# A change to a kernel

A Trainium2 kernel in raw Bass. Each change is traced through the code before it is run; then its result is given, and at the end why.

## The inputs

The reference program's inputs, by name, type and shape:

~~~text
x: float32 [16, 128, 256]
ctx_2048: float32 [16, 128, 256]
mask_BxS2_bf1: bool [16, 128]
mask_Bx1xSxS2_ff0: float32 [16, 1, 128, 128]
mask_BxS2_ik0: int32 [16, 128]
L0_xattn_ln1_w: float32 [256]
L0_xattn_ln1_b: float32 [256]
L0_xattn_q_w: float32 [256, 256]
L0_xattn_q_b: float32 [256]
L0_xattn_k_w: float32 [256, 256]
L0_xattn_k_b: float32 [256]
L0_xattn_v_w: float32 [256, 256]
L0_xattn_v_b: float32 [256]
L0_xattn_cproj_w: float32 [256, 256]
L0_xattn_cproj_b: float32 [256]
L0_xattn_ln2_w: float32 [256]
L0_xattn_ln2_b: float32 [256]
L0_xattn_fc_w: float32 [256, 1024]
L0_xattn_fc_b: float32 [1024]
L0_xattn_proj_w: float32 [1024, 256]
L0_xattn_proj_b: float32 [256]
L1_xattn_Wq: float32 [256, 256]
L1_xattn_bq: float32 [256]
L1_xattn_Wk: float32 [256, 64]
L1_xattn_bk: float32 [64]
L1_xattn_Wv: float32 [256, 64]
L1_xattn_bv: float32 [64]
L1_xattn_Wo: float32 [256, 256]
L1_xattn_bo: float32 [256]
L1_xattn_gamma: float32 [256]
L1_xattn_beta: float32 [256]
L2_xattn_q_w: float32 [256, 256]
L2_xattn_q_b: float32 [256]
L2_xattn_kv_w: float32 [256, 512]
L2_xattn_kv_b: float32 [512]
L2_xattn_out_w: float32 [256, 256]
L2_xattn_out_b: float32 [256]
L2_xattn_postnorm_w: float32 [256]
L2_xattn_mlp_w1: float32 [256, 1024]
L2_xattn_mlp_b1: float32 [1024]
L2_xattn_mlp_w2: float32 [1024, 256]
L2_xattn_mlp_b2: float32 [256]
L3_xattn_Wq: float32 [256, 256]
L3_xattn_Wk: float32 [256, 256]
L3_xattn_Wv: float32 [256, 256]
L3_xattn_Wo: float32 [256, 256]
L3_xattn_ln_gamma: float32 [256]
L3_xattn_ln_beta: float32 [256]
L3_xattn_gate: float32 [1]
~~~

## The kernel

This version passes the check below. Parts that the changes do not touch are left out, as marked.

~~~python
from contextlib import ExitStack
import numpy as np
import concourse.bass as bass
from concourse import mybir
B = 16
T = 128
D = 256
DT = D // 128
INNER = 4 * D
FT = INNER // 128
G = 2
GT = G * T
# ... lines 13 to 19 left out
class Layer:
    def __init__(self, name, heads, head, kv_heads, key_tiles, unit, scale, eps, ln_x=False, ln_c=False,
# ... lines 22 to 32 left out
        for key, tiles, width in [("q", DT, D), ("k", DT, self.kc), ("v", DT, self.kc), ("o", DT, D)] + (
                [("f", DT, INNER), ("m", FT, D)] if mlp else []):
            self.place[key] = (first, tiles, width)
            first += tiles * width
# ... lines 37 to 49 left out
VECTORS = {
# ... lines 51 to 60 left out
def chunks_of(layer):
    found = []
    shapes = dict(q=(D, D), k=(D, layer.kc), v=(D, layer.kc), kv=(D, 2 * layer.kc), o=(D, D), f=(D, INNER),
                  m=(INNER, D))
    for key in MATRICES[layer.name]:
        tall, broad = shapes[key]
        for tile in range(tall // 128):
            for c0 in range(0, broad, 512):
                found.append((layer.name, key, tile, c0, min(512, broad - c0)))
    return found
# ... lines 71 to 77 left out
def side_work(i):
# ... lines 79 to 81 left out
    if real(x) and (layer_of(x).ln_x or layer_of(x).ln_c):
        work.append((("SX", x), 0.0))
    if real(w):
        work += [(("V", w, k), 1.45 if layer_of(w).kc == D else 1.3) for k in range(layer_of(w).key_tiles)]
    if real(x) and (layer_of(x).ln_x or layer_of(x).ln_c):
        work.append((("NX", x), 0.0))
    if real(x):
        work.append((("TX", x), 0.5))
    if real(m) and layer_of(m).mlp:
        work += [(("F", m, c), 1.45) for c in range(FT // 2)]
    if real(x) and not layer_of(x).load_ct:
        work.append((("TC", x), 0.5))
    if real(x):
        work.append((("Q", x), 1.45))
# ... lines 96 to 98 left out
    if real(w) and layer_of(w).float_mask:
        work.append((("MK", w), 0.0))
    if real(a):
        if layer_of(a).name != "L3":
            work.append((("RB", a), 0.0))
        work.append((("TO", a), 0.5))
    if real(m) and layer_of(m).mlp:
        work.append((("M", m, 0), 2.9))
    if real(a):
        work.append((("O", a), 1.45))
    if real(m) and layer_of(m).mlp:
        work.append((("M", m, 1), 2.9))
    if real(a) and layer_of(a).name != "L3":
        work.append((("NP", a), 0.0))
        if layer_of(a).mlp:
            work += [(("MB", a), 0.0), (("TL", a), 0.5)]
    return work
def spread(i):
    places = 2 * len(layer_of(i).units)
    found = [[] for _ in range(places)]
    work = side_work(i)
    total, done, at, low, placed = sum(c for _, c in work), 0.0, 0, {}, {}
    for key, cost in work:
        want = int(done / total * places) if total else 0
        low = {"F": 0, "V": 1, "TO": 4, "O": placed.get("TO", 0) + 2, "Q": placed.get("TX", 0) + 2,
               "K": placed.get("TC", 0) + 2, "TL": placed.get("O", 0) + 2,
               "M": placed.get("F", 0) + 2}.get(key[0], 0)
        if key[0] == "F" and key[2] > 0:
# ... lines 127 to 133 stand in the diff
    def __init__(self, sem, step=1):
        self.sem, self.step, self.count, self.risen = sem, step, {}, set()
    def plan(self, keys):
        for key in keys:
            assert key not in self.count, key
            self.count[key] = len(self.count) + 1
    def rise(self, key):
        assert key in self.count and key not in self.risen, key
        self.risen.add(key)
        return self.sem, self.step
    def at(self, key):
        return self.step * self.count[key]
def xattn_program(nc, ins, out):
    F32, F32R, BF16 = mybir.dt.float32, mybir.dt.float32r, mybir.dt.bfloat16
    ALU, ACT, AX = mybir.AluOpType, mybir.ActivationFunctionType, mybir.AxisListType
    ctx = ExitStack()
    with ctx:
        def sb(name, shape, dt=F32):
            return ctx.enter_context(nc.sbuf_tensor(name, shape, dt))
# ... lines 153 to 155 left out
        def signal(name, step=1):
            signals.append(Signal(ctx.enter_context(nc.semaphore(name)), step))
# ... lines 158 to 185 left out
        o_t = sb("o_t", [128, 2, 256])
        m_neg = sb("m_neg", [128, 2, 8])
        m_parts = sb("m_parts", [128, 2, 128], BF16)
        m_rows = sb("m_rows", [128, 2, 128], BF16)
# ... lines 190 to 198 left out
        ident_b = sb("ident_b", [128, 128], BF16)
# ... lines 200 to 214 left out
        ps_d = [ctx.enter_context(nc.psum_tensor(f"ps_d{i}", [128, 512], F32)) for i in range(2)]
# ... lines 216 to 224 left out
        N = len(units)
        first_unit = [units.index((i,) + layer_of(i).units[0]) for i in range(ITERS)]
        last_unit = [first_unit[i] + len(layer_of(i).units) - 1 for i in range(ITERS)]
        before = {i: [key for key, _ in side_work(i)] for i in (-2, -1)}
        beside = {}
        for i in range(ITERS):
            for p, keys in enumerate(spread(i)):
                beside[first_unit[i] + p // 2, p % 2] = keys
        behind = [key for key, _ in side_work(ITERS)]
        side = before[-2] + before[-1] + [key for n in range(N) for h in range(2) for key in beside[n, h]] + behind
        def in_psum(key):
            return key[0] in ("F", "V", "TX", "TC", "Q", "K", "TO", "M", "O", "TL") or key[0:2] == ("W", "L3")
        uses = [key for key in side if in_psum(key) and not (key[0] == "M" and key[2] == 1)]
        use_of = {key: n for n, key in enumerate(uses)}
        projected = [key for key in side if key[0] in ("Q", "K")]
        temps = [key for key in side if key[0] in ("TX", "TC", "TO", "TL", "F", "Q", "K")]
# ... lines 241 to 252 stand in the diff
        late_keys = [key for key in chunk_keys if key[1] != "L0"]
        def low_by_dve(key):
            return key[1] == "L3" or key[2] == "q" or key[1] == "L0" and key[2] in ("k", "v", "o")
        def low_made(key):
            g = s_out[use_of[key] % 2] if key[1] == "L3" else w_lo_dve if low_by_dve(key) else w_lo
            return g.sem, g.at(key)
        def last_low(layer, matrices):
            return low_made([key for key in of_layer[layer.name] if key[2] in matrices][-1])
        def last_key_load(i):
            layer = layer_of(i)
            return (i, layer.key_tiles - 1, len(K_SLOTS) - 1) if layer.float_mask else (i, "bias")
        def home_of_m(key):
            return ("M", key[1], 0) if key[0] == "M" else key
        def bank(key):
            return ps_s[use_of[home_of_m(key)] % 2]
        def temp(key):
            return t32[temp_of[key] % 4]
        def temp_free(key):
# ... lines 271 to 278 stand in the diff
        const_ready.plan(["eye_b", "select", "mask_f", "count", "bias0", "bias1", "inverse", "ok", "factors"])
        cleared = signal("cleared")
        cleared.plan(["no_max", "v0", "v1", "k0", "k1", "one0", "one1"])
        tanh_ready = signal("tanh_ready")
        tanh_ready.plan(["gate"])
        const_loaded = signal("const_loaded", 16)
        const_loaded.plan(["u8", "i32", "gate"])
        bias_stored = signal("bias_stored", 16)
        bias_stored.plan(["bias", "ok"])
        factor_loaded = signal("factor_loaded", 16)
        factor_loaded.plan(["ok"])
        cols_loaded = {layer.name: signal(f"cols_loaded_{layer.name}", 16) for layer in LAYERS}
        vectors_ready = signal("vectors_ready")
        vectors_ready.plan(["L0", "L1", "L2"])
        v_bias_stored = signal("v_bias_stored", 16)
        v_bias_stored.plan(["v"])
        first_loaded = {key: signal(f"first_loaded_{n}", 16) for n, key in enumerate(of_layer["L0"])}
# ... lines 296 to 314 left out
        z_less = [signal(f"z_less{f}") for f in range(2)]
# ... lines 316 to 327 left out
        a_full, a_out, m_ready = signal("a_full"), signal("a_out"), signal("m_ready")
        b_full, b_out = signal("b_full"), signal("b_out")
        mt_full, mt_out = signal("mt_full"), signal("mt_out")
        pv_full, pv_out = signal("pv_full"), signal("pv_out")
        ot_full, ot_out = signal("ot_full"), signal("ot_out")
# ... lines 333 to 345 left out
        for key in of_layer["L0"]:
            first_loaded[key].plan(["chunk"])
        for n, key in enumerate(late_keys):
# ... lines 349 to 358 left out
        for g in z_less:
            g.plan([n for n in range(N) if is_masked(n)])
# ... lines 361 to 380 left out
        for g in (m_ready, mt_full, mt_out):
            g.plan([n for n in range(N) if not is_masked(n)])
        for g in (pv_full, pv_out, ot_full, ot_out):
            g.plan(range(N))
        def weight(key, layer):
            start, tiles, width = layer.place[key]
            of = w_big if layer.mlp else w_small
            return [t[:, start:start + tiles * width].rearrange("p (k n) -> p k n", k=tiles) for t in of]
# ... lines 389 to 416 left out
        def staged(key):
            width = key[5]
            if key[1] != "L0":
                return raw[late_keys.index(key) % 2][:, 0:width]
# ... lines 421 to 429 left out
            return probs[:].rearrange("p a b -> p (a b)")[:, 256 * n:256 * n + width]
        def homes(key, part):
            _, name, matrix, tile, c0, width = key
# ... lines 433 to 441 left out
            return [(of, to[:, c0:c0 + width])]
        def turned_homes(key, part):
            _, name, matrix, tile, c0, width = key
            layer = LAYERS[int(name[1])]
            d, found = bank(key), []
            for into in range(DT):
                of = d[:, 128 * into:128 * into + 128]
                if matrix in ("q", "k"):
                    n = 128 // layer.head
                    to = by_dimension(weight(matrix, layer)[part][:, into, :], layer.heads)
                    found.append((by_head(of, layer), to[:, n * tile:n * (tile + 1), :]))
                else:
                    found.append((of, weight(matrix, layer)[part][:, into, 128 * tile:128 * tile + 128]))
            return found
        def column_loads(layer):
            c, v, name, found = cols[layer.name], VECTORS[layer.name], layer.prefix, []
            for key, col in (("w1", W1_COL), ("b1", B1_COL)):
                if key in v:
                    of = ins[name + v[key]].rearrange("(c p) -> p c", p=128)
                    found.append((c[:, col:col + of.shape[1]], of))
            if "q" in v:
                of = ins[name + v["q"]].rearrange("(h d) -> d h", d=layer.head)
                per = 128 // layer.heads
                for t in range(DT):
                    found.append((c[:, Q_COL + t:Q_COL + t + 1], of[per * t:per * t + per, :].unsqueeze(2)))
                if "kv" in v:
                    of = ins[name + v["kv"]].rearrange("(h d e) -> e d h", d=layer.head, e=2)[0]
                    found.append((rows[layer.name, "v"][:], v_bias_dram.partition_broadcast(128)))
                else:
                    of = ins[name + v["k"]].rearrange("(h d) -> d h", d=layer.head)
                    found.append((rows[layer.name, "v"][:], ins[name + v["v"]].partition_broadcast(128)))
                per = layer.k_rows // layer.kv_heads
                for t in range(layer.k_tiles):
                    found.append((c[0:layer.k_rows, K_COL + t:K_COL + t + 1],
                                  of[per * t:per * t + per, :].unsqueeze(2)))
            for key in ("o", "m", "gamma", "beta"):
                if key in v:
                    found.append((rows[layer.name, key][:], ins[name + v[key]].partition_broadcast(128)))
            for key, col in (("w2", W2_COL), ("b2", B2_COL), ("f", F_COL)):
                if key in v:
                    of = ins[name + v[key]].rearrange("(c p) -> p c", p=128)
                    found.append((c[:, col:col + of.shape[1]], of))
            return found
# ... lines 485 to 488 left out
        with nc.Block() as block:
            @block.sync
            def _(sp):
                def load_first(key):
                    _, name, matrix, tile, c0, width = key
                    sp.dma_start(staged(key), ins[LAYERS[0].prefix + MATRICES[name][matrix]][
                        128 * tile:128 * tile + 128, c0:c0 + width]).then_inc(*first_loaded[key].rise("chunk"))
                def load_chunk(key):
                    _, name, matrix, tile, c0, width = key
                    n = late_keys.index(key)
                    sp.wait_ge(*low_made(late_keys[n - 2] if n >= 2 else of_layer["L0"][15 + 2 * n]))
                    sp.dma_start(staged(key), ins[name + "_xattn_" + MATRICES[name][matrix]][
                        128 * tile:128 * tile + 128, c0:c0 + width]).then_inc(*raw_loaded[n % 2].rise(key))
# ... lines 502 to 517 left out
                def stack_queries(i):
# ... lines 519 to 523 left out
                    for n, (p0, slot, count) in enumerate(Q_SLOTS):
# ... lines 525 to 527 left out
                def stack_keys(i):
                    layer, s, g = layer_of(i), i % 2, i % GROUPS
                    part = layer.head * layer.kv_heads * GT
                    for k in range(layer.key_tiles):
                        sp.wait_ge(k_written[s][k].sem, k_written[s][k].at(i))
                        for n, (p0, slot, count) in enumerate(K_SLOTS):
# ... lines 534 to 544 left out
                def store_ct(i):
                    if layer_of(i).store_ct:
                        sp.wait_ge(lo_ready.sem, lo_ready.at(("TC", i)))
                        for n, (x, t) in enumerate((("hi", c_hi), ("lo", c_lo))):
# ... lines 549 to 607 left out
            def _(pe):
                def split_product(to, lhs, rhs, start=True, stop=True):
                    n = len(lhs)
                    for i, (a, b) in enumerate(zip(lhs, rhs)):
                        for j, (x, w) in enumerate(((a[0], b[0]), (a[0], b[1]), (a[1], b[0]))):
# ... lines 613 to 636 left out
                def projection(key, matrix, source, width):
                    d = take(key)
                    hi, lo = weight(matrix, layer_of(key[1]))
                    for b in range(G):
                        cut = slice(b * T, b * T + T)
                        last = split_product(d[:, b * width:(b + 1) * width],
# ... lines 643 to 654 left out
                def side_step(key):
# ... lines 656 to 692 left out
                    elif kind == "TO":
                        pe.wait_ge(ot_out.sem, ot_out.at(last_unit[i]))
# ... lines 695 to 713 left out
                            last = split_product(d[:, j * GT:(j + 1) * GT],
                                                 [(hi[:, kt, cut], lo[:, kt, cut]) for kt in range(DT)],
                                                 [(p_hi[:, kt, :], p_lo[:, kt, :]) for kt in range(DT)])
                        last.then_inc(*s_full.rise(key))
                    elif kind == "M":
                        b = key[2]
                        if b == 0:
                            pe.wait_ge(lo_ready.sem, lo_ready.at(("F", i, FT // 2 - 1)))
                            take(key)
                        d = bank(key)
                        hi, lo = weight("m", layer_of(i))
                        cut = slice(b * T, b * T + T)
                        last = split_product(d[:, b * D:(b + 1) * D],
                                             [(hid_hi[:, j, cut], hid_lo[:, j, cut]) for j in range(FT)],
# ... lines 728 to 740 stand in the diff
                    U, KT = layer.unit, layer.key_tiles
                    if n == first_unit[i] and f == 0:
                        pe.wait_ge(q_stacked[s].sem, q_stacked[s].at((i, 2)))
                        pe.wait_ge(k_stacked[s].sem, k_stacked[s].at(last_key_load(i)))
                        if i - GROUPS in masked and i < 2 * GROUPS + 2:
                            pe.wait_ge(bias_cleared.sem, bias_cleared.at(s))
                        if i < 2:
                            pe.wait_ge(cleared.sem, cleared.at("one1"))
                    if n >= 1:
                        pe.wait_ge(a_out.sem, a_out.at((n - 1, f)))
                    for j in range(U // 2):
                        h = h0 + f * (U // 2) + j
                        last = nc.tensor.matmul(
                            ps_a[f][:, j * KT * T:(j + 1) * KT * T], q_stack(i)[0:ROWS, h, cut],
                            k_stack(i)[0:ROWS, :, h // layer.group, cut] if KT == 2 else
                            k_stack(i)[0:ROWS, 0, h // layer.group, cut])
# ... lines 757 to 764 stand in the diff
                    layer, cut = layer_of(i), slice(b * T, b * T + T)
                    pe.wait_ge(mt_out.sem, mt_out.at(n))
                    for f in range(2):
                        if n >= 1:
                            pe.wait_ge(b_out.sem, b_out.at((n - 1, f)))
                        d = ps_b[f]
                        for j in range(4):
                            u, k = (j, f) if layer.key_tiles == 2 else (4 * f + j, 0)
                            to = d[:, j * T:(j + 1) * T]
                            nc.tensor.matmul(to, k_stack(i)[0:ROWS, k, (h0 + u) // layer.group, cut],
                                             q_stack(i)[0:ROWS, h0 + u, cut], start=True, stop=False)
                            last = nc.tensor.matmul(to, select[:, u, :], m_rows[:, n % 2, :], start=False, stop=True)
                        last.then_inc(*b_full.rise((n, f)))
                def turn_scores(n):
                    for f in range(2):
                        if n >= 1:
                            pe.wait_ge(b_out.sem, b_out.at((n - 1, f)))
                        pe.wait_ge(z_less[f].sem, z_less[f].at(n))
                        for j in range(4):
                            last = nc.tensor.transpose(ps_b[f][:, j * T:(j + 1) * T],
                                                       z_half(n, f)[:, j * T:(j + 1) * T], ident[:])
                        last.then_inc(*b_full.rise((n, f)))
                def weighted_values(n):
                    i, b, h0 = units[n]
                    layer, KT = layer_of(i), layer_of(i).key_tiles
                    if n == first_unit[i]:
                        for k in range(KT):
                            key = ("V", i, k)
# ... lines 793 to 799 stand in the diff
                            e = probs[:, (2 * n + half) % 4, j * T:(j + 1) * T]
                            last = nc.tensor.matmul(
                                d[32 * (u % 4):32 * (u % 4) + 32, (u // 4) * T:(u // 4) * T + T],
                                stationary_values(i, b * KT + k, (h0 + u) // layer.group), e, start=k == 0,
                                stop=k == KT - 1)
# ... lines 805 to 811 stand in the diff
                pe.wait_ge(eye_ready.sem, eye_ready.at("eye"))
                for key in before[-2] + before[-1]:
                    side_step(key)
# ... lines 815 to 835 stand in the diff
                        for key in beside[n, 1]:
                            side_step(key)
                for key in behind:
                    side_step(key)
            @block.scalar
            def _(act):
                def full(key):
                    act.wait_ge(s_full.sem, s_full.at(key))
                    return bank(key)
                def left(key):
                    return s_out[use_of[key] % 2].rise(key)
                def evacuate(key, layer, w_col=None, b_col=None):
                    to = temp(key)
                    if temp_of[key] >= 4:
                        act.wait_ge(*temp_free(key))
                    d = full(key)
                    if w_col is None:
                        nc.scalar.activation(flat(to[:]), d[:], ACT.Copy).then_inc(*left(key))
# ... lines 854 to 861 left out
                def side_step(key):
                    kind, i = key[0], key[1]
                    if kind == "W":
                        layer = LAYERS[int(key[1][1])]
                        scale = layer.scale if key[2] == "q" else 1.0
                        if key[1] == "L3":
                            full(key)
                            for of, to in turned_homes(key, 0):
                                last = nc.scalar.activation(to, of, ACT.Copy, scale=scale)
# ... lines 871 to 877 left out
                        for of, to in homes(key, 0):
                            last = nc.scalar.activation(to, of, ACT.Copy, scale=scale)
# ... lines 880 to 943 left out
                def load_ct(i):
                    if layer_of(i).load_ct:
# ... lines 946 to 948 left out
                        for n, (x, t) in enumerate((("hi", c_hi), ("lo", c_lo))):
# ... lines 950 to 955 left out
                        act.dma_start(mask_tok[i % 2][:], ins["mask_Bx1xSxS2_ff0"].rearrange("b o q k -> b (o q) k")[
                            g * G:g * G + G, :, :].rearrange("b q k -> q b k")).then_inc(
                            *mask_loaded[i % 2].rise(i))
                def load_residual(i):
                    if i >= 2:
                        act.wait_ge(y_stored[i % 2].sem, y_stored[i % 2].at(i - 2))
                    if i < 2:
                        act.wait_ge(*low_made(of_layer["L0"][11 if i == 0 else -1]))
                    if i >= GROUPS:
                        act.wait_ge(y_stored[i % 2].sem, y_stored[i % 2].at(i - GROUPS))
                    act.dma_start(x_tok[i % 2][:], tokens(x_dram[i // GROUPS], i)).then_inc(
                        *residual_loaded[i % 2].rise(i))
                def load_columns(layer):
                    g = cols_loaded[layer.name]
# ... lines 970 to 975 stand in the diff
                        z = z_half(n, 1)[:, j * T:(j + 1) * T]
                        last = nc.scalar.activation(z, z, ACT.Identity, scale=-1.0, bias=m_neg[:, n % 2, 4 + j:5 + j])
                    last.then_inc(*z_less[1].rise(n))
                load_columns(LAYERS[0])
                act.wait_ge(const_loaded.sem, const_loaded.at("gate"))
                nc.scalar.activation(gate[:, 1:2], gate[:, 0:1], ACT.Tanh).then_inc(*tanh_ready.rise("gate"))
                act.wait_ge(eye_ready.sem, eye_ready.at("half"))
                nc.scalar.activation(act_spare[:, 1:2], minus_half[:, 0:1], ACT.Exp)
                for key in before[-2] + before[-1]:
                    side_step(key)
                for key in of_layer["L0"][8:14]:
                    _, name, matrix, tile, c0, width = key
                    act.dma_start(staged(key), ins[LAYERS[0].prefix + MATRICES[name][matrix]][
                        128 * tile:128 * tile + 128, c0:c0 + width]).then_inc(*first_loaded[key].rise("chunk"))
                with nc.allow_non_contiguous_dma(reason="a few hundred elements, once"):
                    act.dma_start(v_bias_dram.unsqueeze(1), ins["L2_xattn_kv_b"].rearrange(
                        "(n e) -> n e", e=2)[:, 1:2]).then_inc(*v_bias_stored.rise("v"))
# ... lines 993 to 1010 stand in the diff
                                                 scale=-1.0 if is_masked(n) and f else 1.0).then_inc(
                                *b_out.rise((n, f)))
                        if n == first_unit[units[n][0]]:
                            if real(units[n][0] - 1):
                                load_residual(units[n][0] - 1)
                            if real(units[n][0] + 1):
                                load_mask(units[n][0] + 1)
# ... lines 1018 to 1030 stand in the diff
            @block.vector
            def _(dve):
                def full(key):
                    dve.wait_ge(s_full.sem, s_full.at(key))
                    return bank(key)
                def left(key):
                    return s_out[use_of[home_of_m(key)] % 2].rise(home_of_m(key))
                def tick():
                    steps["n"] += 1
                    return step_sem, 1
                def here():
                    dve.wait_ge(step_sem, steps["n"])
                def norm_stats(f, i, source, eps, square):
                    for b in range(G):
# ... lines 1045 to 1073 left out
                def side_step(key):
                    kind, i = key[0], key[1]
                    if kind == "W" and key[1] == "L3":
                        scale = LAYERS[3].scale if key[2] == "q" else 1.0
                        dve.wait_ge(w_hi.sem, w_hi.at(key))
                        for n, ((of, lo), (_, hi)) in enumerate(zip(turned_homes(key, 1), turned_homes(key, 0))):
# ... lines 1080 to 1157 left out
                    elif kind == "MK":
# ... lines 1159 to 1197 left out
                def maxima(n):
                    i, b, h0 = units[n]
                    layer = layer_of(i)
                    U, p = layer.unit, n % 2
                    if layer.float_mask:
                        if n == first_unit[i]:
                            dve.wait_ge(mask_clamped.sem, mask_clamped.at(i))
                        if is_masked(n - 2):
                            dve.wait_ge(b_full.sem, b_full.at((n - 2, 1)))
                        for f in range(2):
                            dve.wait_ge(a_full.sem, a_full.at((n, f)))
                            nc.vector.tensor_copy(spare[:, f:f + 1], minus_half[:, 0:1])
                            for j in range(4):
                                u = 4 * f + j
                                last = nc.vector.tensor_tensor_reduce(
                                    out=z_half(n, f)[:, j * T:(j + 1) * T], in0=ps_a[f][:, j * T:(j + 1) * T],
                                    in1=mask_tok[i % 2][:, b, :], scale=1.0, scalar=-LARGEST, op0=ALU.add,
                                    op1=ALU.max, accum_out=m_neg[:, p, u:u + 1])
                                if j < 3:
                                    last.then_inc(*tick())
                            last.then_inc(*a_out.rise((n, f)))
                        return
                    for f in range(2):
                        dve.wait_ge(a_full.sem, a_full.at((n, f)))
                        nc.vector.tensor_reduce(
                            out=m_neg[:, p, f * (U // 2):(f + 1) * (U // 2)],
                            in_=ps_a[f][:].rearrange("p (h k) -> p h k", h=U // 2), axis=AX.X, op=ALU.max,
                            negate=True).then_inc(*a_out.rise((n, f)))
                    dve.wait_ge(a_out.sem, a_out.at((n, 1)))
                    nc.vector.tensor_copy(m_parts[:, p, 0:U], m_neg[:, p, 0:U]).then_inc(*tick())
                    here()
                    nc.vector.tensor_tensor(out=m_parts[:, p, 8:8 + U], in0=m_neg[:, p, 0:U], in1=m_parts[:, p, 0:U],
                                            op=ALU.subtract).then_inc(*m_ready.rise(n))
                def divide(n):
                    i, b, h0 = units[n]
                    layer = layer_of(i)
                    U, HD = layer.unit, layer.head
                    if n == first_unit[i] and i >= 2:
# ... lines 1236 to 1243 stand in the diff
                        out=by_head(heads_out[i % 2][:, b, h0 * HD:(h0 + U) * HD], layer), in0=d[:, :, 0:HD],
                        in1=r_inv[:, n % 2, 0:U].unsqueeze(2).broadcast_to([128, U, HD]), op=ALU.mult).then_inc(
                        *ot_out.rise(n))
                def clear_and_mask():
                    for s in range(2):
                        nc.vector.memset(values[s][:], 0.0).then_inc(*cleared.rise(f"v{s}"))
                    nc.vector.memset(m_parts[:], 0.0).then_inc(*cleared.rise("no_max"))
                    for s in range(2):
                        nc.vector.memset(f32(stacks[s][:, 32 * GT:48 * GT]), 0.0).then_inc(*cleared.rise(f"k{s}"))
                    for s in range(2):
                        nc.vector.memset(stacks[s][PR:PR + 1, 0:16 * GT], 1.0).then_inc(*cleared.rise(f"one{s}"))
                    dve.wait_ge(eye_ready.sem, eye_ready.at("eye"))
                    nc.vector.tensor_copy(ident_b[:], ident[:]).then_inc(*const_ready.rise("eye_b"))
                    nc.vector.tensor_tensor(
# ... lines 1258 to 1277 left out
                    nc.vector.tensor_scalar(q, q, layer.scale, None, ALU.mult).then_inc(
                        *vectors_ready.rise(layer.name))
                def later_vectors():
                    scale_query_bias(LAYERS[1])
                    dve.wait_ge(factor_loaded.sem, factor_loaded.at("ok"))
                    dve.wait_ge(tanh_ready.sem, tanh_ready.at("gate"))
                    nc.vector.tensor_scalar(gate[:, 2:2 + B], gate[:, 2:2 + B], gate[:, 1:2], None,
                                            ALU.mult).then_inc(*const_ready.rise("factors"))
                for key in before[-2][0:-2]:
                    side_step(key)
                scale_query_bias(LAYERS[0])
                for key in before[-2][-2:]:
                    side_step(key)
                clear_and_mask()
# ... lines 1292 to 1297 stand in the diff
                    for s in range(2):
                        if n == first_unit[2 * GROUPS - 1 + s] + 1:
                            dve.wait_ge(b_full.sem, b_full.at((n - 2, 1)))
                            nc.vector.memset(stacks[s][PR:PR + 1, 40 * GT:48 * GT], 0.0).then_inc(
# ... lines 1302 to 1314 stand in the diff
            def _(pool):
                def power(f, i):
                    pool.wait_ge(spread_ready[f].sem, spread_ready[f].at(i))
                    nc.gpsimd.tensor_tensor(out=rstd[f][:], in0=variance[f][:], in1=minus_half[:],
                                            op=ALU.pow).then_inc(*rstd_ready[f].rise(i))
                def low_half(key, hi, lo):
                    pool.wait_ge(hi_ready.sem, hi_ready.at(key))
                    nc.gpsimd.tensor_tensor(out=lo, in0=temp(key)[:], in1=f32(hi), op=ALU.subtract).then_inc(
                        *lo_ready.rise(key))
                def side_step(key):
                    kind, i = key[0], key[1]
                    if kind == "W" and not low_by_dve(key):
                        pool.wait_ge(w_hi.sem, w_hi.at(key))
                        pairs = list(zip(homes(key, 1), homes(key, 0)))
# ... lines 1329 to 1376 left out
                        nc.gpsimd.tensor_tensor(out=x_tok[s][:], in0=x_tok[s][:],
                                                in1=repeat(rows[layer_of(i).name, "m"][:], G), op=ALU.add).then_inc(
                            *mlp_bias_added.rise(i))
                def scores_less_maxima(n):
                    pool.wait_ge(a_out.sem, a_out.at((n, 0)))
                    z = z_half(n, 0).rearrange("p (h k) -> p h k", h=4)
                    nc.gpsimd.tensor_tensor(out=z, in0=z, in1=m_neg[:, n % 2, 0:4].unsqueeze(2).broadcast_to(
                        [128, 4, T]), op=ALU.subtract).then_inc(*z_less[0].rise(n))
                nc.gpsimd.memset(ident[:], 0.0).then_inc(*eye_ready.rise("zero"))
                nc.gpsimd.memset(minus_half[:], -0.5).then_inc(*eye_ready.rise("half"))
                pool.wait_ge(eye_ready.sem, eye_ready.at("half"))
                nc.gpsimd.affine_select(out=ident[:], in_=ident[:], compare_op=ALU.not_equal, fill=1.0, base=0,
                                        pattern=[[-1, 128]], channel_multiplier=1).then_inc(*eye_ready.rise("eye"))
                for key in before[-2] + before[-1]:
# ... lines 1391 to 1398 stand in the diff
                    side_step(key)
def kernel(**inputs):
    import numpy as _np
    import concourse.bacc as _bacc
    from concourse import mybir as _mybir
    from concourse.bass_utils import run_bass_kernel_spmd as _run
    nc = _bacc.Bacc("TRN2", target_bir_lowering=False, num_devices=1)
    arrays, ins = {}, {}
    for name, a in inputs.items():
        a = _np.ascontiguousarray(a)
        if a.dtype == _np.bool_:
            a = a.view(_np.uint8)
        arrays[f"in_{name}_dram"] = a
        ins[name] = nc.dram_tensor(f"in_{name}_dram", a.shape, _mybir.dt.from_np(a.dtype), kind="ExternalInput").ap()
# ... lines 1413 to 1416 left out
~~~

## The check

Each version is built for the chip and then run in the instruction-level simulator with its race detector on. The run must end, and the outputs must be finite and agree with the reference within bounds. A version can fail by a data race, a semaphore race, a deadlock, NaN or inf, wrong values, a read of memory that it has not written, or a refusal by the build. The simulator fills memory that was never written with NaN and refuses most reads of bytes that still belong to an earlier tile. The race detector takes semaphore waits and drains, with what follows from them, as order. Queue order serves between TensorE's matmuls and transposes, except in the row-tile case below; on another engine it does not order a compute instruction's write after an earlier compute instruction's read, whatever the distance. It also counts as data races, when nothing orders them, two engines on one PSUM bank and 32-partition quadrant, reads included; two matmuls from different row tiles of one tiling mode into one bank and quadrant; and two Pool instructions in which different Q7 cores both read or both write the same 16 partitions, the cores being counted from each operand's start partition. A wait on an engine's compute instruction covers its earlier compute instructions. Most reads of SBUF or PSUM bytes last written under another tensor's name are refused, padding included.

## Change 1, to the kernel above

~~~diff
--- before.py
+++ after.py
@@ -127,7 +127,7 @@
             want = placed["F"]
         at = min(max(at, want, low), places - 1)
         placed[key[0]] = at
-        found[at].append(key)
+        found[min(at, places - 4) if key[0] == "MK" else at].append(key)
         done += cost
     return found
 class Signal:
@@ -241,12 +241,6 @@
         temp_of = {key: n for n, key in enumerate(temps)}
         def is_masked(n):
             return 0 <= n < N and layer_of(units[n][0]).float_mask
-        att_uses = []
-        for n in range(N + 2):
-            att_uses += [("MT", n)] if n < N and not is_masked(n) else []
-            att_uses += [("OT", n - 2)] if n >= 2 else []
-            att_uses += [("PV", n - 1)] if 1 <= n <= N else []
-        att_use_of = {key: n for n, key in enumerate(att_uses)}
         halves = [(n, f) for n in range(N) for f in range(2)]
         chunk_keys = [key for key in side if key[0] == "W"]
         of_layer = {layer.name: [("W",) + c for c in CHUNKS[layer.name]] for layer in LAYERS}
@@ -271,8 +265,8 @@
             was = temps[temp_of[key] - 4]
             g = parts_ready if was[0] in ("Q", "K") else lo_ready
             return g.sem, g.at(was)
-        def att_bank(key):
-            return ps_d[att_use_of[key] % 2]
+        outputs_place, maxima_place = ps_d[0][:, 0:256], ps_d[0][:, 256:320].bitcast(BF16)
+        values_place = ps_d[1][:, 0:256]
         eye_ready = signal("eye_ready")
         eye_ready.plan(["zero", "half", "eye"])
         const_ready = signal("const_ready")
@@ -728,13 +722,6 @@
                                              [(hi[:, j, :], lo[:, j, :]) for j in range(FT)])
                         if b == 1:
                             last.then_inc(*s_full.rise(key))
-                def att_take(key):
-                    n = att_use_of[key]
-                    if n >= 2:
-                        kind, u = att_uses[n - 2]
-                        g = {"MT": mt_out, "PV": pv_out, "OT": ot_out}[kind]
-                        pe.wait_ge(g.sem, g.at(u))
-                    return att_bank(key)
                 def scores_for_maxima(n, f):
                     i, b, h0 = units[n]
                     layer, s, cut = layer_of(i), i % 2, slice(b * T, b * T + T)
@@ -757,8 +744,11 @@
                     last.then_inc(*a_full.rise((n, f)))
                 def turn_maxima(n):
                     pe.wait_ge(m_ready.sem, m_ready.at(n))
-                    d = att_take(("MT", n))
-                    nc.tensor.transpose(d[:, 0:64].bitcast(BF16), m_parts[:, n % 2, :], ident_b[:]).then_inc(
+                    if n >= 1 and not is_masked(n - 1):
+                        pe.wait_ge(mt_out.sem, mt_out.at(n - 1))
+                    if n >= 4:
+                        pe.wait_ge(ot_out.sem, ot_out.at(n - 4))
+                    nc.tensor.transpose(maxima_place, m_parts[:, n % 2, :], ident_b[:]).then_inc(
                         *mt_full.rise(n))
                 def scores_less_maxima(n):
                     i, b, h0 = units[n]
@@ -793,7 +783,9 @@
                             g = s_out[use_of[key] % 2]
                             pe.wait_ge(g.sem, g.at(key))
                     pe.wait_ge(b_out.sem, b_out.at((n, 1)))
-                    d = att_take(("PV", n))
+                    if n >= 1:
+                        pe.wait_ge(pv_out.sem, pv_out.at(n - 1))
+                    d = values_place
                     for k in range(KT):
                         for u in range(layer.unit):
                             half, j = (k, u) if KT == 2 else (u // 4, u % 4)
@@ -805,7 +797,11 @@
                     last.then_inc(*pv_full.rise(n))
                 def turn_outputs(n):
                     pe.wait_ge(pv_out.sem, pv_out.at(n))
-                    d = att_take(("OT", n))
+                    if n >= 1:
+                        pe.wait_ge(ot_out.sem, ot_out.at(n - 1))
+                    if n + 2 < N and not is_masked(n + 2):
+                        pe.wait_ge(mt_out.sem, mt_out.at(n + 2))
+                    d = outputs_place
                     for j in range(layer_of(units[n][0]).unit // 4):
                         last = nc.tensor.transpose(d[:, j * T:(j + 1) * T], o_t[:, n % 2, j * T:(j + 1) * T], ident[:])
                     last.then_inc(*ot_full.rise(n))
@@ -815,21 +811,24 @@
                 for f in range(2):
                     scores_for_maxima(0, f)
                 pe.wait_ge(const_ready.sem, const_ready.at("select"))
+                turn_maxima(0)
+                for f in range(2):
+                    scores_for_maxima(1, f)
                 for n in range(N + 2):
-                    if n < N and not is_masked(n):
-                        turn_maxima(n)
-                    if n + 1 < N:
+                    for key in beside[n, 0] if n < N else ():
+                        side_step(key)
+                    if n >= 2:
+                        turn_outputs(n - 2)
+                    if n + 1 < N and not is_masked(n + 1):
+                        turn_maxima(n + 1)
+                    if n + 2 < N:
                         for f in range(2):
-                            scores_for_maxima(n + 1, f)
+                            scores_for_maxima(n + 2, f)
                     if n < N:
-                        for key in beside[n, 0]:
-                            side_step(key)
                         if is_masked(n):
                             turn_scores(n)
                         else:
                             scores_less_maxima(n)
-                    if n >= 2:
-                        turn_outputs(n - 2)
                     if 1 <= n <= N:
                         weighted_values(n - 1)
                     if n < N:
@@ -970,6 +969,9 @@
                     for n, (to, of) in enumerate(column_loads(layer)):
                         with nc.allow_non_contiguous_dma(reason="a few hundred elements, once in a layer"):
                             act.dma_start(to, of).then_inc(*g.rise(n))
+                def keep_maxima(n):
+                    act.wait_ge(mt_full.sem, mt_full.at(n))
+                    nc.scalar.activation(m_rows[:, n % 2, :], maxima_place, ACT.Copy).then_inc(*mt_out.rise(n))
                 def maxima_less_scores(n):
                     act.wait_ge(a_out.sem, a_out.at((n, 1)))
                     for j in range(4):
@@ -993,18 +995,17 @@
                 load_columns(LAYERS[1])
                 load_columns(LAYERS[3])
                 act.wait_ge(*last_low(LAYERS[0], ("o",)))
+                keep_maxima(0)
                 for n in range(N + 1):
                     if n == first_unit[11]:
                         act.wait_ge(v_bias_stored.sem, v_bias_stored.at("v"))
                         act.wait_ge(mlp_bias_added.sem, mlp_bias_added.at(GROUPS - 1))
                         load_columns(LAYERS[2])
-                    if n < N and not is_masked(n):
-                        act.wait_ge(mt_full.sem, mt_full.at(n))
-                        nc.scalar.activation(m_rows[:, n % 2, :], att_bank(("MT", n))[:, 0:64].bitcast(BF16),
-                                             ACT.Copy).then_inc(*mt_out.rise(n))
                     if n < N:
                         for key in beside[n, 0]:
                             side_step(key)
+                        if n + 1 < N and not is_masked(n + 1):
+                            keep_maxima(n + 1)
                         for f in range(2):
                             act.wait_ge(b_full.sem, b_full.at((n, f)))
                             nc.scalar.activation(probs[:, (2 * n + f) % 4, :], ps_b[f][:], ACT.Exp,
@@ -1018,13 +1019,13 @@
                     if n:
                         act.wait_ge(pv_full.sem, pv_full.at(n - 1))
                         width = layer_of(units[n - 1][0]).unit * 32
-                        nc.scalar.activation(o_t[:, (n - 1) % 2, 0:width], att_bank(("PV", n - 1))[:, 0:width],
+                        nc.scalar.activation(o_t[:, (n - 1) % 2, 0:width], values_place[:, 0:width],
                                              ACT.Copy).then_inc(*pv_out.rise(n - 1))
-                    if is_masked(n + 1):
-                        maxima_less_scores(n + 1)
                     if n < N:
                         for key in beside[n, 1]:
                             side_step(key)
+                    if is_masked(n + 2):
+                        maxima_less_scores(n + 2)
                 load_residual(ITERS - 1)
                 for key in behind:
                     side_step(key)
@@ -1236,8 +1237,11 @@
                         dve.wait_ge(s_full.sem, s_full.at(("TO", i - 2)))
                     if n == first_unit[i] and i == 1:
                         dve.wait_ge(bias_stored.sem, bias_stored.at("ok"))
-                    dve.wait_ge(ot_full.sem, ot_full.at(n))
-                    d = att_bank(("OT", n))[:, 0:U * 32].rearrange("p (h e) -> p h e", e=32)
+                    if n + 3 < N and not is_masked(n + 3):
+                        dve.wait_ge(mt_out.sem, mt_out.at(n + 3))
+                    else:
+                        dve.wait_ge(ot_full.sem, ot_full.at(n))
+                    d = outputs_place[:, 0:U * 32].rearrange("p (h e) -> p h e", e=32)
                     nc.vector.reciprocal(r_inv[:, n % 2, 0:U].unsqueeze(2), d[:, :, HD:HD + 1]).then_inc(*tick())
                     here()
                     nc.vector.tensor_tensor(
@@ -1292,6 +1296,7 @@
                 for key in before[-1]:
                     side_step(key)
                 maxima(0)
+                maxima(1)
                 for n in range(N + 2):
                     if n == first_unit[1]:
                         later_vectors()
@@ -1302,13 +1307,14 @@
                                 *bias_cleared.rise(s))
                     if n == first_unit[12]:
                         scale_query_bias(LAYERS[2])
-                    if n + 1 < N:
-                        maxima(n + 1)
-                    for h in range(2):
-                        if h == 1 and n >= 2:
-                            divide(n - 2)
-                        for key in beside[n, h] if n < N else ():
-                            side_step(key)
+                    for key in beside[n, 0] if n < N else ():
+                        side_step(key)
+                    if n + 2 < N:
+                        maxima(n + 2)
+                    if n >= 2:
+                        divide(n - 2)
+                    for key in beside[n, 1] if n < N else ():
+                        side_step(key)
                 for key in behind:
                     side_step(key)
             @block.gpsimd
@@ -1391,8 +1397,8 @@
                     side_step(key)
                 for n in range(N):
                     for h in range(2):
-                        if h == 0 and is_masked(n + 1):
-                            scores_less_maxima(n + 1)
+                        if h == 1 and is_masked(n + 2):
+                            scores_less_maxima(n + 2)
                         for key in beside[n, h]:
                             side_step(key)
                 for key in behind:
~~~

### Trace

1. The hunks in order.
 - `spread`: "MK" is capped at place `places - 4`.
 - `att_uses` and `att_bank` go. Now `ps_d[0]` holds outputs (fp32 columns 0..255) and maxima (256..319 as BF16), and `ps_d[1]` holds values.
 - `att_take` goes, and its waits with it.
 - `turn_maxima`, `weighted_values` and `turn_outputs` get explicit waits on `mt_out`, `pv_out` and `ot_out`.
 - PE loop: maxima are turned one unit ahead and scores computed two ahead.
 - ACT: `keep_maxima` is one ahead; `maxima_less_scores` moves to n+2.
 - DVE: `divide(n)` may wait `mt_out(n+3)`; `maxima` is two ahead.
 - Pool: `scores_less_maxima(n+2)` runs at h == 1.

2. Operands. `ps_d[0][:, 256:320].bitcast(BF16)` is 128 BF16 values starting at byte 1024 of a 2048-byte bank. The PE transpose has unit step, even length and a 4-byte-aligned start, so each element lands at its own address, as the Trainium skill's PSUM page states. ACT reads BF16 from PSUM, which is legal. Outputs and maxima do not accumulate, so cleared written-bits harm neither. Values alone accumulate, in the other bank.

3. Can two engines meet on `ps_d[0]`? Take PE step 10, all units unmasked. `turn_outputs(8)` waits `pv_out(8)`, `ot_out(7)` and `mt_out(10)`, so DVE's divide(7) and ACT's read of maxima 10 are over. `turn_maxima(11)` waits `m_ready(11)`, `mt_out(10)` and `ot_out(7)`. DVE `divide(8)` must stay away from both `turn_maxima(11)` and ACT's read 11. It waits `mt_out(11)`, which rises after ACT's read, which followed `mt_full(11)`. That PE instruction comes after `turn_outputs(8)`, so the lost `ot_full` wait is implied. The next PE writer, `turn_outputs(9)`, waits `ot_out(8)`. The bank is closed here.

4. Edges of the same bank. At n = 0, `turn_maxima(0)` has no predecessor and `keep_maxima(0)` follows it. `turn_maxima(1..3)` precede or accompany outputs still guarded by `mt_out`. When n+3 is masked or at least N, divide(n) waits `ot_full(n)`; no maxima n+3 exists, and both `turn_outputs(n+1)` and `turn_maxima(n+4)` wait `ot_out(n)`. A last unmasked p before masked units has its read closed by `turn_outputs(p-2)` waiting `mt_out(p)`.

5. `ps_d[1]`: `weighted_values(n)` waits `pv_out(n-1)`, and ACT reads after `pv_full(n)`. DVE never touches this bank.

6. Rings.
 - `m_parts[:, p]`: maxima(n+2) needs `a_full(n+2)`, and scores(n+2) follow `turn_maxima(n+1)` and `turn_maxima(n)` on PE.
 - `m_rows`: `keep_maxima(n+1)` waits `mt_full(n+1)` from PE step n, after `scores_less_maxima(n-1)` in step n-1.
 - `probs`: exp of n+1 waits `b_full` from PE step n+1, after `weighted_values(n-1)` in step n.
 - `o_t`: `pv_full(n-1)` comes after `turn_outputs(n-3)`.
 - `r_inv`: `turn_outputs(n)` waited `ot_out(n-1)`.

7. Is there a cycle? At step k DVE does maxima(k+2), then divide(k-2), which waits `mt_out(k+1)`. That needs `m_ready(k+1)` (DVE step k-1), PE's `turn_maxima(k+1)`, and ACT's `beside[k, 0]`. PE's `turn_outputs(k-2)` needs `pv_out(k-2)` and `mt_out(k)` from ACT step k-1, and `ot_out(k-3)` from DVE step k-1. `scores_for_maxima(k+2)` needs `a_out(k+1)`. Masked maxima(k+2) waits `b_full((k, 1))`; PE issues `turn_scores(k)` after scores(k+2) and needs only `z_less(k)`, made by Pool and ACT in step k-2, and `b_out(k-1)`. No cycle.

8. Item starts. The first scores of an item are now at step F-2. `outputs_place` gives 32 columns per head including the denominator column HD, so HD is below 32; q stacks hold at least 16 heads. A unit has 8 heads with one key tile, hence at least 4 units per item. The s = 0 memset is at F15+1, and scores(F16) at F16-2, which is F15+2 or later, so `bias_cleared` rises in time. The s = 1 memset at F16+1 precedes F17-2. MK at place `places - 4` is h = 0 of step F-2, just ahead of maxima(F), so the clamp is in time. `TO` at place 4 or later is step F+2, after divide of the previous last unit at F+1. The loads and stacking on SP are left out.

9. Masked to unmasked, `m_neg`. Let L be item 15's last unit. Unmasked maxima(L+2) overwrites `m_neg[:, L % 2]`, read by ACT and Pool for unit L. Formerly scores(L+2) came after `turn_scores(L)`, which waits `z_less`. Now it comes before. ACT's read (step L-2) is covered by `turn_outputs(L-2)` waiting `pv_out(L-2)` from ACT step L-1. Pool's read (step L-2, before place 3 keys) has no direct wait in the main loop. (Place 3 if the item has four units.) The same holds for L+1 against L-1.

10. Does side work cover Pool? `low_half` raises `lo_ready` on Pool, and later products need such halves: Q at least 2 places after TX, K at least 2 after TC. With four units, TX near place 1 or 2 and Q at 3 or 4 cover Pool's read of L-1, because that read stands before place 1. A TC at place 3 with K at 5 covers L. A layer that loads its context has no TC, and then cover for L depends on other keys. The definitions of `x`, `w` and `a` and the layer table are left out, so this is not settled; no printed line shows a certain race.

11. Unmasked to masked: maxima(F8) overwrites `m_neg` last read in maxima(F8-2), and `a_full(F8)` follows `turn_maxima(F8-2)` and its `m_ready` wait. Closed. `z_half` storage is left out.

12. Weighing. Bank sharing, the boldest new access, is closed by `dve.wait_ge(mt_out.sem, mt_out.at(n + 3))` together with PE's `ot_out` and `mt_out` waits. The remaining risk is Pool's read of `m_neg` at the end of the masked layer, ordered only through side work. No deadlock was found. The forecast is a pass, with a data race as the main alternative.

Verdict before the run: it passes the check (chance of passing: 60 in 100).

### Result

The version failed with a data race.

~~~text
RaceCondition: Single-core race (core 0)
WRITE(m_neg) without proper synchronization with prior op READ(m_neg) which is Pool instruction #274, but this WRITE is only synchronized with Pool instructions through #272.
Prior Instruction I-21231 :  PL TensorTensor wait:S[a_out]>=189 out=[dt.float32@stacks1_set+5120:[[6144, 128], [1, 512]]] in=[dt.float32@stacks1_set+5120:[[6144, 128], [1, 512]], dt.float32@m_neg_set:[[16, 128], [1, 4], [0, 128]]] op=AluOpType.subtract  update:S[z_less0]++1
Current Instruction I-18703 : DVE TensorReduce wait:S[a_full]>=193 out=[dt.float32@m_neg_set:[[16, 128], [1, 2]]] in=[dt.float32@ps_a0_set:[[512, 128], [256, 2], [1, 256]]] op=AluOpType.max axis=AxisListType.X negate=True  update:S[a_out]++1
~~~

## Trying a fix

Steps 9 and 10 found it. `a_out`>=189 is Pool's `scores_less_maxima(94)`; `a_full`>=193 is DVE's `maxima(96)`, an unmasked write to the same half of `m_neg`. The masked branch's `b_full` wait must serve this boundary also, for units 96 and, likely, 97.

~~~diff
--- before.py
+++ after.py
@@ -1198,4 +1198,6 @@
                         nc.vector.tensor_tensor(out=flat(h[:]), in0=d[:], in1=flat(h[:]), op=ALU.add).then_inc(*left(key))
                 def maxima(n):
+                    if is_masked(n - 2):
+                        dve.wait_ge(b_full.sem, b_full.at((n - 2, 1)))
                     i, b, h0 = units[n]
                     layer = layer_of(i)
@@ -1204,6 +1206,4 @@
                         if n == first_unit[i]:
                             dve.wait_ge(mask_clamped.sem, mask_clamped.at(i))
-                        if is_masked(n - 2):
-                            dve.wait_ge(b_full.sem, b_full.at((n - 2, 1)))
                         for f in range(2):
                             dve.wait_ge(a_full.sem, a_full.at((n, f)))
~~~

`b_full((n - 2, 1))` follows PE's waits on both `z_less` signals, so Pool's and ACT's reads of `m_neg` end before either parity is overwritten. PE issues `turn_scores(n - 2)` in its own step n-2, right after the scores that `maxima(n)` awaits anyway, needing nothing from DVE's later work, so no cycle is expected. A second race at a layer boundary, in left-out lines, remains the main risk; a pass is more likely. Chance of passing: 74 in 100.

The patched version passed the check.

Of the two steps that the try credits, only step 9 found the fault; step 10 took unit 94's read for covered. The run confirms that the wait closes the race and brings no deadlock in the simulator; the patched version was not run on a chip. It cures the fault, with more order than needed: both reduces also wait for PE's score transposes of unit n-2, so that overlap is lost at the masked-to-unmasked boundary. Waiting for `z_less[0].at(n - 2)` there would have been narrower. The order of the two waits in the masked branch changes too; neither hunk was tested alone.

## Why change 1 failed

The Trainium skill's overview has the deciding rule: engines run in parallel and are ordered only through semaphores. Before the change, PE issued the scores of unit n after `turn_scores(n - 2)`, whose `z_less` wait made `a_full` carry Pool's read to DVE. A late Pool would subtract another unit's maxima on a chip too (not run).

The trace in hindsight. Step 9 found the place: "Pool's read (step L-2, before place 3 keys) has no direct wait in the main loop." Step 10 then let it go. It said that early side keys "cover Pool's read of L-1", assuming that a TX key near place 1 or 2 stands behind the read and that Q follows at place 3 or 4.

Each item has two equal batches of units, so an item starts on an even unit. The masked run then ends on an odd unit, and unit 94 is L-1, the very case declared covered. The message refutes that cover. Step 10 offered guessed placements: it named `lo_ready`, but traced no wait to a rise that Pool makes after the read and that PE takes before scores(96).

The comparison was printed: `maxima` has an `is_masked(n - 2)` wait in its masked branch and none in the other. Step 12 then forecast a pass over a hole that step 9 had itself written down.

To carry over. When a software pipeline is deepened so that a producer is issued ahead of the instruction whose wait used to carry a reader's release, check every reused buffer, above all at each change of mode, such as masked to unmasked. Name the semaphore that orders each old reader before the new write; optional side work is not one until its waits are traced.
